# A change to a kernel

A Trainium2 kernel in raw Bass. Each change is traced through the code before it is run; then its result is given, and at the end why.

## The inputs

From the reference program:

~~~python
kernel_name = 'mk_metaformer_d1_conv_nchw128_r2_7d71d3'
_drawn_inputs = setup_inputs
def setup_inputs(seed: int=0):
    np.random.seed(seed)
    _w = jnp.asarray
    def _rec_inputs():
        import jax
        import jax.numpy as jnp
        _gk = jax.random.key(seed)
        x = 7.22e-05 + 1 * jax.random.normal(jax.random.fold_in(_gk, 1), (16, 64, 32, 32), jnp.float32)
        return x
    x = _rec_inputs()
    def _L0_conv_setup():
        import jax, jax.numpy as jnp
        import numpy as np
        from jax import lax
        def _conv2d_nchw(x, w, pad_h):
            return lax.conv_general_dilated(x, w, window_strides=(1, 1), padding=((pad_h, pad_h), (0, 0)), dimension_numbers=('NCHW', 'OIHW', 'NCHW'))
        key = jax.random.key(seed)
        ks = jax.random.split(key, 7)
        B, C, S, W = (16, 64, 32, 32)
        NH = 64
        return {'image': jax.random.normal(ks[0], (B, C, S, W), dtype=jnp.float32), 'w_itos': jax.random.normal(ks[1], (4 * NH, C, 3, 1), dtype=jnp.float32) * 0.05, 'b_itos': jax.random.normal(ks[2], (4 * NH,), dtype=jnp.float32) * 0.05, 'w_stos': jax.random.normal(ks[3], (4 * NH, NH, 3, 1), dtype=jnp.float32) * 0.05, 'b_stos': jax.random.normal(ks[4], (4 * NH,), dtype=jnp.float32) * 0.05, 'h0': jax.random.normal(ks[5], (NH, W, 1), dtype=jnp.float32), 'c0': jax.random.normal(ks[6], (NH, W, 1), dtype=jnp.float32)}
    _L0_conv_all = _L0_conv_setup()
    _L0_conv_in = {k: v for k, v in _L0_conv_all.items() if k in ('w_itos', 'b_itos', 'w_stos', 'b_stos', 'h0', 'c0')}
    del _L0_conv_all
    def _L0_ffn_setup():
        import jax, jax.numpy as jnp
        import numpy as np
        B, S, D, E, H, O, K = (256, 1024, 64, 32, 256, 64, 8)
        key = jax.random.key(seed)
        k0, k1, k2, k3 = jax.random.split(key, 4)
        x = jax.random.normal(k0, (B, S, D), dtype=jnp.float32)
        gate_w = jax.random.normal(k1, (E, D), dtype=jnp.float32) * (1.0 / np.sqrt(D))
        gate_b = jnp.zeros((E,), dtype=jnp.float32)
        weight1 = jax.random.uniform(k2, (E, D + 1, H), dtype=jnp.float32, minval=-1.0, maxval=1.0) * (1.0 / np.sqrt(D + 1))
        weight2 = jax.random.uniform(k3, (E, H + 1, O), dtype=jnp.float32, minval=-1.0, maxval=1.0) * (1.0 / np.sqrt(H + 1))
        return {'x': x, 'gate_w': gate_w, 'gate_b': gate_b, 'weight1': weight1, 'weight2': weight2}
    _L0_ffn_all = _L0_ffn_setup()
    _L0_ffn_in = {k: v for k, v in _L0_ffn_all.items() if k in ('gate_w', 'gate_b', 'weight1', 'weight2')}
    del _L0_ffn_all
    return {'x': x, 'L0_conv_w_itos': _L0_conv_in['w_itos'], 'L0_conv_b_itos': _L0_conv_in['b_itos'], 'L0_conv_w_stos': _L0_conv_in['w_stos'], 'L0_conv_b_stos': _L0_conv_in['b_stos'], 'L0_conv_h0': _L0_conv_in['h0'], 'L0_conv_c0': _L0_conv_in['c0'], 'L0_ffn_gate_w': _L0_ffn_in['gate_w'], 'L0_ffn_gate_b': _L0_ffn_in['gate_b'], 'L0_ffn_weight1': _L0_ffn_in['weight1'], 'L0_ffn_weight2': _L0_ffn_in['weight2']}
def setup_inputs(seed=0):
    import zlib
    import numpy as np
    out = dict(_drawn_inputs(seed))
    spreads = {'L0_ffn_gate_b': (0.0, 0.1)}
    factors = {'L0_conv_b_stos': 3.137,
     'L0_ffn_gate_w': 8.0,
     'L0_ffn_weight1': 8.0,
     'L0_ffn_weight2': 8.0}
    for name, (base, spread) in spreads.items():
        noise = np.random.default_rng([zlib.crc32(name.encode()), seed]).standard_normal(out[name].shape)
        drawn = base * np.exp(spread * noise) if base else spread * noise
        out[name] = jnp.asarray(drawn.astype(out[name].dtype))
    for name, factor in factors.items():
        out[name] = (out[name] * factor).astype(out[name].dtype)
    return out
~~~

## The kernel

This version passes the check below. Parts that the changes do not touch are left out, as marked.

~~~python
from contextlib import ExitStack
import concourse.bass as bass
from concourse import mybir
F32 = mybir.dt.float32
F16 = mybir.dt.float16
ACT = mybir.ActivationFunctionType
ALU = mybir.AluOpType
AX = mybir.AxisListType
B, C, S, W = 16, 64, 32, 32
E, K, H = 32, 8, 256
NB = B // 2
HALF_E = E // 2
COLS = NB * W
RT = 4
TOK = RT * W
NT = S // RT
NG = NB // 2
QUAD = 4
GATES = 4 * C
LAST = S - 1
GATE_ORDER = (3, 2, 0, 1)
O, F, I, G = range(4)
# ... lines 23 to 25 left out
N_TAPS = len(W_TAPS)
# ... lines 27 to 32 left out
DMA = 16
FIRST_PARTS = slice(0, 256), slice(256, 512), slice(512, 1024)
LOAD_STEPS = (1, 2), (1, 2), (1, 2), (1, 2), (1, 2), (1, 2), (0, 1, 2, 3), (0, 1, 2)
LAST_R = slice(0, 4), slice(4, 8), slice(8, 16)
# ... lines 37 to 40 left out
def half(h):
    return slice(C * h, C * h + C)
# ... lines 43 to 45 left out
def metaformer(nc, x, w_itos, b_itos, w_stos, b_stos, h0, c0, gate_w, gate_b, w1, w2, out, scratch0, scratch1):
    ctx = ExitStack()
    with ctx:
        def sb(name, shape, dt=F32):
            return ctx.enter_context(nc.sbuf_tensor(name, shape, dt))
        def sem(name):
            return ctx.enter_context(nc.semaphore(name))
        ident = sb("ident", [128, 128])
# ... lines 54 to 57 left out
        c_first = sb("c_first", [128, W])
        w_stack = sb("w_stack", [128, 2, N_TAPS, 128])
        w_hi = sb("w_hi", [128, N_TAPS, GATES], F16)
        w_lo = sb("w_lo", [128, N_TAPS, GATES], F16)
        b_rows = sb("b_rows", [4, 2, 2 * C])
        bias = sb("bias", [128, 4])
        gw_rows = sb("gw_rows", [2 * E, 2 * C])
        gw_mean = sb("gw_mean", [2 * E, 1])
        gw = sb("gw", [128, 2 * E])
        gbias = sb("gbias", [128, 1])
# ... lines 68 to 77 stand in the diff
        r0 = sb("r0", [128, 2, B])
        r0t = sb("r0t", [B, 2, TOK])
        rb_xr = sb("rb_xr", [128, 2, NB * TOK])
        rb = rb_xr[:, 0, :].rearrange("p (b t) -> p b t", b=NB)
        xr = rb_xr[:, 1, :].rearrange("p (s b w) -> p s b w", s=RT, b=NB)
        x_split = sb("x_split", [128, 2, 2, RT * COLS], F16)
        x_hi, x_lo = ([x_split[:, p, m, :].rearrange("p (s c) -> p s c", s=RT) for p in range(2)] for m in range(2))
        h_hi = [sb(f"h_hi{p}", [128, NB, PAD], F16) for p in range(2)]
        h_lo = [sb(f"h_lo{p}", [128, NB, PAD], F16) for p in range(2)]
        sg_i = sb("sg_i", [128, COLS])
        h32 = sb("h32", [128, 2, COLS])
        cell = sb("cell", [128, 2, COLS])
        fc = sb("fc", [128, COLS])
        xtok = sb("xtok", [128, NT, B, C])
        st1 = sb("st1", [128, B, BN])
        v1 = sb("v1", [128, 4, B])
        r1 = sb("r1", [128, 2, B])
        r1t = sb("r1t", [B, TOK])
        rbf = sb("rbf", [128, NG, TOK])
        lgr = sb("lgr", [128, 2, NG, TOK])
        lg = sb("lg", [128, NG, NT, TOK])
        cands = sb("cands", [128, NG, 2 * K])
        top = sb("top", [128, NG, K])
        top_e = sb("top_e", [128, NG, K])
        gb_max = sb("gb_max", [128, NG])
        gb_sub = sb("gb_sub", [128, NG])
        esum = sb("esum", [128, NG])
        rsum = sb("rsum", [128, NG])
        pooled = sb("pooled", [128, NG, C])
        pmean = sb("pmean", [128, NG])
        tail_room = sb("tail_room", [128, NG * NT * TOK])
        exps = [tail_room[:, NT * TOK * g:NT * TOK * g + NT * TOK] for g in range(NG)]
# ... lines 110 to 121 stand in the diff
        ps_t = psum[4:6]
        ps_lg, ps_r, ps_ig = psum[6], psum[6], psum[7][:, 0:COLS]
        W_BANKS, W_READY = (0, 0, 1, 2, 2), (2, 2, 3, 5, 5)
        PICK_BANKS = psum[4:6] + psum[0:2]
        RB_BANKS = psum[1], psum[3], psum[7], psum[0]
        POOL_BANKS = psum[6], psum[3], psum[7], psum[2]
# ... lines 128 to 140 stand in the diff
        s_gate_centered = sem("s_gate_centered")
        s_gate_turned = sem("s_gate_turned")
        s_gate_kept = sem("s_gate_kept")
        s_raw_logits = sem("s_raw_logits")
        s_rsum = sem("s_rsum")
        s_w_sum = sem("s_w_sum")
        s_w_mean = sem("s_w_mean")
        s_x_weights = sem("s_x_weights")
        s_w_turned = sem("s_w_turned")
# ... lines 150 to 198 left out
        s_scaled_logits = sem("s_scaled_logits")
        s_last_logits = sem("s_last_logits")
        s_last_h = sem("s_last_h")
        s_last_x1 = sem("s_last_x1")
        s_gelu_table = sem("s_gelu_table")
        s_exp_table = sem("s_exp_table")
        s_early = sem("s_early")
        s_top = sem("s_top")
        s_sub = sem("s_sub")
# ... lines 208 to 214 stand in the diff
        s_picks_kept = sem("s_picks_kept")
        s_pooled = sem("s_pooled")
        s_centered = sem("s_centered")
        s_pooled_turned = sem("s_pooled_turned")
# ... lines 219 to 234 stand in the diff
        block = ctx.enter_context(nc.Block())
        @block.sync
        def _(q):
            def load_x(u, halves):
                for h in halves:
                    q.dma_start(xc[half(h), :, u, :], x_cm[h, :, :, u * TOK:u * TOK + TOK]).then_inc(s_x[u], DMA)
            def load_experts(n):
                m = n // 2
                some = slice(E // 8 * m, E // 8 * m + E // 8)
                if n % 2 == 0:
                    q.dma_start(w1s[half(m // 2 % 2), E // 4 * (m // 4) + E // 8 * (m % 2):][:, 0:E // 8, :],
                                w1[some, 0:C, :].rearrange("e c h -> c e h")).then_inc(s_expert_w_in, DMA)
                else:
                    q.dma_start(w2s[:, some, :, :], w2[some, 0:H, :].rearrange("e (j k) o -> j e k o", k=2)) \
                        .then_inc(s_expert_w_in, DMA)
            def spread_r0(u):
# ... lines 251 to 254 left out
                for h in range(2):
                    q.dma_start(rb[half(h), :, :], scratch0[u % 2].rearrange("(b h) t -> h b t", h=2)[h]
                                .partition_broadcast(C)).then_inc(s_rb_in, DMA)
            def spread_r1(u):
                q.wait_ge(s_r1_kept, u + 1)
                wait(q, s_rbf_in, QUAD * DMA * u)
# ... lines 261 to 263 left out
                r_g = scratch1.rearrange("(g q) t -> q g t", q=QUAD)
                for k in range(QUAD):
                    q.dma_start(rbf[E * k:E * k + E, :, :], r_g[k].partition_broadcast(E)).then_inc(s_rbf_in, DMA)
# ... lines 267 to 271 left out
            for h in range(2):
                q.dma_start(h_first[half(h), :], h0.rearrange("c w one -> c (w one)")).then_inc(s_init_in, DMA)
                q.dma_start(c_first[half(h), :], c0.rearrange("c w one -> c (w one)")).then_inc(s_init_in, DMA)
            for h in range(2):
                for n, b in enumerate((b_itos, b_stos)):
                    q.dma_start(b_rows[:, n, half(h)], b.rearrange("(g c) -> g c", c=C)).then_inc(s_bias_in, DMA)
            load_x(2, (0, 1))
            q.wait_ge(s_gate_zeroed, 1)
            for h in range(2):
# ... lines 281 to 289 stand in the diff
            for t in range(NT):
                if t > 1:
                    spread_r1(t - 2)
                for i in LOAD_STEPS[t]:
                    q.wait_ge(s_h32, RT * t + i + 1)
                    if t < 4:
                        load_x(4 + t, (i - LOAD_STEPS[t][0],))
                    else:
                        load_experts(piece)
# ... lines 299 to 304 stand in the diff
            for n, part in enumerate(FIRST_PARTS):
                q.wait_ge(s_y_sum, n + 1)
                q.dma_start(out_cm[0, :, 0, part], ys[0][half(0), part]).then_inc(s_out[0], DMA)
            for b in range(1, NB):
                q.wait_ge(s_y_sum, 2 * b + 3)
                q.dma_start(out_cm[0, :, b, :], ys[b][half(0), :]).then_inc(s_out[0], DMA)
            for h in range(2):
                q.wait_ge(s_out[h], (NB + 2) * DMA)
        @block.gpsimd
        def _(p):
            p.memset(gw_rows[:, :], 0.0).then_inc(s_gate_zeroed, 1)
            p.memset(ident[:, :], 0.0).then_inc(s_const, 1)
            p.wait_ge(s_const, 1)
            p.affine_select(out=ident[:, :], in_=ident[:, :], compare_op=ALU.not_equal, fill=1.0,
# ... lines 319 to 325 left out
            def residual(t, i):
# ... lines 327 to 329 left out
                p.tensor_tensor(here, here, h32[:, i % 2, :].rearrange("p (b w) -> p b w", w=W), ALU.add) \
                    .then_inc(s_x1, 1)
            def scale_rows(u, k):
                p.wait_ge(s_rb_in, 2 * DMA * u)
                p.wait_ge(s_x_lo, 2 * u + k - 1)
                toks = slice(2 * W * k, 2 * W * k + 2 * W)
                p.tensor_tensor(xr[:, 2 * k:2 * k + 2, :, :], xc[:, :, u, toks].rearrange("p b (s w) -> p s b w", w=W),
                                rb[:, :, toks].rearrange("p b (s w) -> p s b w", w=W), ALU.mult).then_inc(s_xr, 1)
            def lo_of_x(u, k):
                p.wait_ge(s_x_hi, 2 * u + k + 1)
                rows = slice(2 * k, 2 * k + 2)
                p.tensor_tensor(x_lo[u % 2][:, rows, :], xr[:, rows, :, :].rearrange("p s b w -> p s (b w)"),
                                x_hi[u % 2][:, rows, :], ALU.subtract).then_inc(s_x_lo, 1)
# ... lines 343 to 353 left out
            def scale_tokens(u, k):
                p.wait_ge(s_r1, u + 1)
                p.wait_ge(s_xtok, 2 * u + 2)
                here = xtok[:, u, 8 * k:8 * k + 8, :]
                p.tensor_tensor(here, here, r1[:, u % 2, 8 * k:8 * k + 8].unsqueeze(2).to_broadcast([128, 8, C]),
                                ALU.mult).then_inc(s_xtok_scaled, 1)
            p.wait_ge(s_const, 3)
            for k in range(2):
                p.wait_ge(s_x_var, 4 * k + 4)
                part = slice(8 * k, 8 * k + 8)
                p.tensor_tensor(r0[:, 0, part], v0[:, 3, part], pow_exp[:, part], ALU.pow).then_inc(s_r0, 1)
            p.wait_ge(s_bias_in, 4 * DMA)
            p.tensor_tensor(b_rows[:, 0, :], b_rows[:, 0, :], b_rows[:, 1, :], ALU.add).then_inc(s_bias_sum, 1)
            p.wait_ge(s_bias_sum, 1)
            p.wait_ge(s_init_in, 4 * DMA)
            p.tensor_copy(cell[:, 0, :].rearrange("p (b w) -> p b w", w=W),
                          c_first[:, :].unsqueeze(1).to_broadcast([128, NB, W])).then_inc(s_first_cell, 1)
            p.wait_ge(s_h_hi, 1)
            p.tensor_tensor(h_lo[0][:, :, 1:W + 1], h_first[:, :].unsqueeze(1).to_broadcast([128, NB, W]),
# ... lines 373 to 375 left out
            for t in range(NT):
# ... lines 377 to 393 left out
                    residual(t, 2)
                    if t + 1 < NT:
                        lo_of_x(t + 1, 0)
                if t > 0:
                    rsqrt1(t - 1)
                if t + 1 < NT:
                    residual(t, 3)
                    lo_of_x(t + 1, 1)
                if t > 0:
# ... lines 403 to 409 stand in the diff
            for k in range(2):
                p.wait_ge(s_r1, NT + 1 + k)
                scale_tokens(NT - 1, k)
            p.wait_ge(s_marked, 2)
            tokens = lg[:, 1, :, :].rearrange("p t k -> p (t k)")
            p.tensor_tensor(tokens, tokens, exps[1], ALU.subtract).then_inc(s_pick[1], 1)
        @block.scalar
        def _(a):
            def hi_of_x0():
                for k in range(2):
                    a.wait_ge(s_x0_turned, k + 1)
                    a.activation(x_hi[0][:, :, 4 * W * k:4 * W * k + 4 * W].rearrange("p s (b w) -> p s b w", w=W),
                                 ps_t[k][:, :].rearrange("p (b s w) -> p s b w", s=RT, w=W), ACT.Copy) \
                        .then_inc(s_x_hi, 1)
            def hi_of_x(u, k):
                a.wait_ge(s_xr, 2 * (u - 1) + k + 1)
                rows = slice(2 * k, 2 * k + 2)
                a.activation(x_hi[u % 2][:, rows, :], xr[:, rows, :, :].rearrange("p s b w -> p s (b w)"), ACT.Copy) \
                    .then_inc(s_x_hi, 1)
            def hi_part(slot, par):
                a.activation(h_hi[par][:, :, 1:W + 1], h32[:, slot, :].rearrange("p (b w) -> p b w", w=W), ACT.Copy) \
                    .then_inc(s_h_hi, 1)
            def step(n):
# ... lines 433 to 435 left out
                if n == LAST:
                    a.activation(pmean[:, :], pow_exp[:, 0:NG], ACT.Exp).then_inc(s_exp_table, 1)
# ... lines 438 to 453 left out
            def keep_tokens(u):
                for k in range(2):
                    a.wait_ge(s_x1_turned, 2 * u + k + 1)
                    a.activation(xtok[:, u, 8 * k:8 * k + 8, :].rearrange("p b c -> p (b c)"), ps_t[k][:, :], ACT.Copy) \
                        .then_inc(s_xtok, 1)
            def keep_r0t(u):
                a.wait_ge(s_r0_turned, u)
                wait(a, s_r0_stored, DMA * (u - 2))
                a.activation(r0t[:, u % 2, :], ps_r[0:B, 0:TOK], ACT.Copy).then_inc(s_r0_kept, 1)
            def keep_r1t(u):
                a.wait_ge(s_r1_turned, u + 1)
                wait(a, s_r1_stored, DMA * u)
                a.activation(r1t[:, :], ps_r[0:B, 0:TOK], ACT.Copy).then_inc(s_r1_kept, 1)
            def keep_logits(u):
                a.wait_ge(s_logits, u + 1)
                a.activation(lgr[:, u % 2, :, :].rearrange("p g t -> p (g t)"), ps_lg[:, :], ACT.Copy) \
# ... lines 470 to 475 left out
            a.activation(pmean[:, :], pow_exp[:, 0:NG], ACT.Sigmoid).then_inc(s_table, 1)
            a.wait_ge(s_conv_w_in, 4 * DMA)
            for m in range(2):
                for tap in range(2):
                    a.activation(w_stack[:, m, tap, 0:C], w_rows[:, m, 0, tap:3 * C:3], ACT.Identity,
                                 accum_out=w_sum[:, m, tap:tap + 1]).then_inc(s_w_sum, 1)
            a.wait_ge(s_w_sum, 4)
            a.activation(w_mean[:, :, :], w_sum[:, :, :], ACT.Copy, scale=-1.0 / C).then_inc(s_w_mean, 1)
            a.wait_ge(s_w_mean, 1)
            for n in X_TAPS:
                tap = W_TAPS[n][1]
                for m in range(2):
                    a.activation(w_stack[:, m, n, 0:C], w_rows[:, m, 0, tap:3 * C:3], ACT.Identity,
                                 bias=w_mean[:, m, tap:tap + 1]).then_inc(s_x_weights, 1)
            def hi_of_weights(n):
                a.wait_ge(s_w_turned, W_READY[n])
                a.activation(w_hi[:, n, :], ps_weights(n), ACT.Copy).then_inc(s_w_hi, 1)
# ... lines 493 to 496 left out
            a.activation(h_hi[0][:, :, 1:W + 1], h_first[:, :].unsqueeze(1).to_broadcast([128, NB, W]), ACT.Copy) \
# ... lines 498 to 502 left out
            a.activation(bias[:, :], pre[G][:, 0:4], ACT.Copy).then_inc(s_bias_kept, 1)
            a.wait_ge(s_bias_kept, 1)
            for t in range(NT):
# ... lines 506 to 512 left out
                if 0 < t and t + 2 < NT:
                    keep_r0t(t + 2)
                if t == 0:
                    hi_of_x(1, 0)
                elif t + 1 < NT:
                    hi_of_x(t + 1, 1)
                else:
                    keep_logits(NT - 2)
                step(RT * t + 3)
                if t == 0:
# ... lines 523 to 529 stand in the diff
            keep_tokens(NT - 1)
            def exponentials(g):
                a.wait_ge(s_top, 2 * g + 2)
                a.activation(gb_max[:, g:g + 1], top[:, g, 0:1], ACT.Identity, bias=gbias[:, :]).then_inc(s_sub, 1)
                a.wait_ge(s_sub, 2 * g + 1)
                a.activation(gb_sub[:, g:g + 1], gb_max[:, g:g + 1], ACT.Identity, bias=gbias[:, :], scale=-1.0) \
                    .then_inc(s_sub, 1)
                a.wait_ge(s_sub, 2 * g + 2)
                tokens = lg[:, g, :, :].rearrange("p t k -> p (t k)")
                a.activation(tokens if g == 1 else exps[g], tokens, ACT.Exp, bias=gb_sub[:, g:g + 1],
# ... lines 540 to 542 left out
            def keep_picks(g):
                if g > 1:
                    a.wait_ge(s_pooled, g - 1)
                for k in range(2):
                    a.wait_ge(s_picks_turned, 2 * g + k + 1)
                    a.activation(pick_t[:, g % 2, 4 * k:4 * k + 4, :].rearrange("p t e -> p (t e)"),
                                 PICK_BANKS[2 * (g % 2) + k][:, :], ACT.Copy).then_inc(s_picks_kept, 1)
            exponentials(0)
            exponentials(1)
            keep_picks(0)
            exponentials(2)
            exponentials(3)
            for g in range(1, NG):
                keep_picks(g)
# ... lines 557 to 575 stand in the diff
            for b in range(1, NB):
                a.wait_ge(s_y_sum, 2 * b + 3)
                a.dma_start(out_cm[1, :, b, :], ys[b][half(1), :]).then_inc(s_out[1], DMA)
        @block.vector
        def _(v):
            def variances(st, var, s_var, done, eps):
                v.tensor_tensor(var[:, 0, :], st[:, :, 1], st[:, :, 4], ALU.subtract).then_inc(s_var, 1)
                v.scalar_tensor_tensor(var[:, 1, :], st[:, :, 2], C * eps, st[:, :, 5], ALU.add, ALU.add) \
                    .then_inc(s_var, 1)
                v.wait_ge(s_var, done + 1)
# ... lines 586 to 588 left out
                v.scalar_tensor_tensor(var[:, 3, :], var[:, 1, :], 1.0 / C, var[:, 2, :], ALU.mult, ALU.add) \
                    .then_inc(s_var, 1)
            def stats0(u, banks, k, a=0, z=8):
                v.wait_ge(s_x_turned, 2 * u + k + 1)
                for b in range(a, z):
                    ins = v.bn_stats(st0[:, u % 2, 8 * k + b, :], banks[k][:, C * b:C * b + C])
                if z == 8:
                    ins.then_inc(s_x_stats, 1)
# ... lines 597 to 600 left out
            def scale_tokens0(k):
                v.wait_ge(s_r0, k + 1)
                v.tensor_tensor(xtok[:, 0, 8 * k:8 * k + 8, :], ps_t[k][:, :].rearrange("p (b c) -> p b c", c=C),
                                r0[:, 0, 8 * k:8 * k + 8].unsqueeze(2).to_broadcast([128, 8, C]), ALU.mult) \
                    .then_inc(s_x0_scaled, 1)
            def lo_of_x0(k):
                v.wait_ge(s_x_hi, k + 1)
                cols = slice(4 * W * k, 4 * W * k + 4 * W)
                v.tensor_tensor(x_lo[0][:, :, cols].rearrange("p s (b w) -> p s b w", w=W),
                                ps_t[k][:, :].rearrange("p (b s w) -> p s b w", s=RT, w=W),
                                x_hi[0][:, :, cols].rearrange("p s (b w) -> p s b w", w=W), ALU.subtract) \
                    .then_inc(s_x_lo, 1)
            def lo_part(n, slot, par):
                v.wait_ge(s_h_hi, n + 2)
                v.tensor_tensor(h_lo[par][:, :, 1:W + 1], h32[:, slot, :].rearrange("p (b w) -> p b w", w=W),
                                h_hi[par][:, :, 1:W + 1], ALU.subtract).then_inc(s_h_lo, 1)
            def new_state(n):
# ... lines 618 to 622 left out
                v.tensor_tensor(h32[:, par, :], cell[:, par, :], pre[O][:, 0:COLS], ALU.mult).then_inc(s_h32, 1)
            def new_cell(n):
# ... lines 625 to 627 left out
                for h in range(2):
                    v.tensor_tensor(ps_ig[half(h), :], sg_i[half(1 - h), :], pre[G][half(1 - h), 0:COLS], ALU.mult) \
# ... lines 630 to 634 left out
                v.tensor_tensor(cell[:, 1 - par, :], ps_ig, fc[:, :], ALU.add).then_inc(s_cell, 1)
# ... lines 636 to 638 left out
            def stats1(u, a, b):
                v.wait_ge(s_xtok, 2 * u + 2)
                for k in range(a, b):
                    ins = v.bn_stats(st1[:, k, :], xtok[:, u, k, :])
                if b == B:
                    ins.then_inc(s_x1_stats, 1)
# ... lines 645 to 648 left out
            def scale_logits(u):
                v.wait_ge(s_logits, u + 1)
                v.wait_ge(s_rbf_in, QUAD * DMA * (u + 1))
                v.tensor_tensor(lg[:, :, u, :], ps_lg[:, :].rearrange("p (g t) -> p g t", t=TOK), rbf[:, :, :],
# ... lines 653 to 656 left out
            for k in range(2):
                stats0(0, ps_t, k)
                v.wait_ge(s_x_stats, k + 1)
                part = slice(8 * k, 8 * k + 8)
                variances(st0[:, 0, part, :], v0[:, :, part], s_x_var, 4 * k, EPS_CONV)
            scale_tokens0(0)
            for n in H_TAPS[0:2]:
                lo_of_weights(n)
            scale_tokens0(1)
            for n in X_TAPS:
                lo_of_weights(n)
            lo_of_x0(0)
            lo_of_weights(H_TAPS[2])
            lo_of_x0(1)
            for k in range(2):
# ... lines 672 to 678 stand in the diff
                v.wait_ge(s_gate_centered, 2)
                for h in range(2):
                    blk = gw_rows[E * h:E * h + E, C * h:C * h + C]
                    v.tensor_scalar(blk, blk, gw_mean[E * h:E * h + E, :], None, ALU.subtract) \
                        .then_inc(s_gate_centered, 1)
# ... lines 684 to 690 stand in the diff
                    variances0(2)
                if i == 0 and 0 < t and u - 1 < NT:
                    variances0(u - 1)
                if i == 1 and t > 0:
                    stats1(t - 1, 8, 12)
                if i == 2 and t > 0:
                    variances1(t - 1, t)
                if i == 3 and u < NT:
                    stats0(u, ps_t, 1, 0, 4)
# ... lines 700 to 733 left out
            v.tensor_tensor(here, here, pre[O][:, 0:COLS].rearrange("p (b w) -> p b w", w=W), ALU.add) \
                .then_inc(s_last_x1, 1)
            best_early(NG - 1)
            wait(v, s_r1, NT - 1)
            for k in range(2):
                v.wait_ge(s_x1_turned, 2 * NT - 1 + k)
                for b in range(8):
                    ins = v.bn_stats(st1[:, 8 * k + b, :], ps_t[k][:, C * b:C * b + C])
                ins.then_inc(s_x1_stats, 1)
                v.wait_ge(s_x1_stats, NT + k)
                part = slice(8 * k, 8 * k + 8)
# ... lines 745 to 747 left out
            def best(g):
                v.wait_ge(s_r1_spread, g + 1)
                v.tensor_tensor(lg[:, g, NT - 2:NT, :], lgr[:, :, g, :],
# ... lines 751 to 771 left out
            v.wait_ge(s_early, NG)
# ... lines 773 to 781 left out
            mark(3)
            pick(3)
            v.wait_ge(s_rsum, NG)
            for g in range(NG):
                v.wait_ge(s_pooled, g + 1)
                v.tensor_scalar(pooled[:, g, :], POOL_BANKS[g][:, 0:C], rsum[:, g:g + 1], None, ALU.mult) \
                    .then_inc(s_centered, 1)
                v.wait_ge(s_centered, 3 * g + 1)
                v.tensor_reduce(pmean[:, g:g + 1], pooled[:, g, :], AX.X, ALU.add).then_inc(s_centered, 1)
# ... lines 791 to 807 stand in the diff
                                rsum[:, a:z].unsqueeze(2).to_broadcast([128, z - a, C]), ALU.mult).then_inc(s_o_n, 1)
            for n in range(2):
                v.wait_ge(s_y, n + 1)
                part = FIRST_PARTS[n]
                v.tensor_tensor(ys[0][:, part], Y_BANKS[6 - 6 * n][:, part], xc[:, 0, 2 * n:2 * n + 2, :].rearrange("p t k -> p (t k)"),
                                ALU.add).then_inc(s_y_sum, 1)
            for n in range(1, 2 * NB):
                b, k = n // 2, n % 2
                g, m = b // 2, b % 2
                done = 4 * g + 2 * k + m
                v.wait_ge(s_y, done + 2)
                v.tensor_tensor(ys[b][:, 512 * k:512 * k + 512], Y_BANKS[done % 8][:, :],
                                xc[:, b, 4 * k:4 * k + 4, :].rearrange("p t k -> p (t k)"), ALU.add).then_inc(s_y_sum, 1)
        @block.tensor
        def _(pe):
            def turn(out_, in_, rows):
                return pe.transpose(out_, in_, ident[0:rows, 0:rows])
            def products(gates, passes, first, s_done=None):
                for m, (w, tap, data) in enumerate(passes):
                    for gate in gates:
                        for h in range(2):
                            to = half(1 - h) if gate in SWAPPED else half(h)
                            ins = pe.matmul(pre[gate][to, 0:COLS], w[half(h), tap, C * GATE_ORDER[gate]:][:, 0:C],
                                            data[half(h)], start=first and m == 0,
                                            stop=s_done is not None and m == len(passes) - 1)
                        if s_done is not None and m == len(passes) - 1:
                            ins.then_inc(s_done[gate], 1)
# ... lines 835 to 857 left out
            def turn_in(banks, image):
                for k in range(2):
                    for b in range(4):
                        ins = turn(banks[k][:, 128 * b:128 * b + 128], image(4 * k + b), 128)
                    ins.then_inc(s_x_turned, 1)
            def turn_r0(u):
                pe.wait_ge(s_r0, u + 2)
                turn(ps_r[0:B, 0:TOK], r0[:, u % 2, :], 128).then_inc(s_r0_turned, 1)
            def turn_x1(u):
# ... lines 867 to 870 left out
                for k in range(2):
                    pe.wait_ge(s_x_stats, min(2 * (u + AHEAD) + k + 1, 2 * NT))
                    for b in range(4):
                        ins = turn(ps_t[k][:, 128 * b:128 * b + 128], xc[:, 4 * k + b, u, :], 128)
                    ins.then_inc(s_x1_turned, 1)
            def logits(u):
# ... lines 877 to 880 left out
                for j in range(2):
                    ins = pe.matmul(ps_lg[C * j:C * j + C, :], gw[:, :], xc[:, j::2, u, :], start=True, stop=True)
                ins.then_inc(s_logits, 1)
            def turn_r1(u):
                pe.wait_ge(s_r1, u + 1)
                turn(ps_r[0:B, 0:TOK], r1[:, u % 2, :], 128).then_inc(s_r1_turned, 1)
# ... lines 887 to 897 left out
                if i == 3 and t == 0:
                    pe.wait_ge(s_r0_kept, 1)
                    turn_r0(2)
            def between(t, i):
                if i == 0 and t == 0:
                    pe.wait_ge(s_x[2], 2 * DMA)
                    turn_in(ps_t, lambda b: xc[:, b, 2, :])
                if i == 0 and t > 0:
                    turn_x1(t - 1)
# ... lines 907 to 914 stand in the diff
                if i == 2 and t == NT - 1:
                    logits(NT - 2)
                if i == 2 and t + AHEAD < NT:
                    wait(pe, s_xtok, 2 * t)
                    pe.wait_ge(s_x_stats, 2 * (t + AHEAD))
                    pe.wait_ge(s_x[t + AHEAD], 2 * DMA)
# ... lines 921 to 927 stand in the diff
                    wait(pe, s_scaled_logits, t - 1)
                    turn_r0(t + 2)
            pe.wait_ge(s_const, 2)
            for k in range(2):
                pe.wait_ge(s_x0_in[k], 2 * DMA)
                for b in range(4):
                    ins = turn(ps_t[k][:, 128 * b:128 * b + 128], xc[:, 4 * k + b, 0, :], 128)
                ins.then_inc(s_x_turned, 1)
            def turn_weights(n):
                w, tap = W_TAPS[n]
                for m in range(2):
                    rows = w_rows[:, m, 1, tap:3 * C:3] if w else w_stack[:, m, n, 0:C]
                    for d in range(2):
                        ins = pe.matmul(ps_weights(n)[half(d), 128 * m:128 * m + 128], rows, ident[:, :], start=True, stop=True)
                ins.then_inc(s_w_turned, 1)
            def turn_x0(k):
                pe.wait_ge(s_x0_scaled, k + 1)
                for b in range(4):
                    ins = turn(ps_t[k][:, 128 * b:128 * b + 128],
                               xtok[:, 0, 8 * k + 2 * b:8 * k + 2 * b + 2, :].rearrange("p b c -> p (b c)"), 128)
                ins.then_inc(s_x0_turned, 1)
# ... lines 949 to 956 left out
            turn_in(psum[6:8], lambda b: xc[:, b, 1, :])
            turn_x0(1)
            pe.wait_ge(s_bias_sum, 1)
            turn(pre[G][:, 0:4], b_rows[:, 0, :], 4).then_inc(s_bias_turned, 1)
# ... lines 961 to 980 left out
            def spread(g, u):
                for q in range(QUAD):
                    c = QUAD * g + q
                    ins = pe.matmul(RB_BANKS[g][E * q:E * q + E, TOK * (u % 2):TOK * (u % 2) + TOK],
                                    r1[:, u % 2, c:c + 1].to_broadcast([128, E]), ident[:, :], start=True, stop=True)
                return ins
            def stay_busy(count):
                for _ in range(count):
                    turn(IDLE_BANK[:, 0:128], ident[:, :], 128)
            pe.wait_ge(s_cell, LAST)
            pe.wait_ge(s_r1, NT - 1)
            for g in range(NG):
                spread(g, NT - 2)
            for g in range(NG):
# ... lines 995 to 998 left out
            def turn_picks(g):
                pe.wait_ge(s_pick[g], 1)
                if g == 1:
                    pe.wait_ge(s_last_logits, NG)
                wait(pe, s_picks_kept, 2 * (g - 1))
                for k in range(2):
                    for m in range(4):
                        ins = turn(PICK_BANKS[2 * (g % 2) + k][:, 128 * m:128 * m + 128], lg[:, g, 4 * k + m, :], 128)
                    ins.then_inc(s_picks_turned, 1)
            def pool(g):
                pe.wait_ge(s_picks_kept, 2 * g + 2)
                pe.wait_ge(s_xtok_scaled, 2 * NT)
                for m in range(NT):
                    for k in range(QUAD):
                        ins = pe.matmul(POOL_BANKS[g][E * k:E * k + E, 0:C], pick_t[:, g % 2, m, E * k:E * k + E],
                                        xtok[:, m, QUAD * g + k, :], start=m == 0,
                                        stop=m == NT - 1)
                ins.then_inc(s_pooled, 1)
            turn_picks(0)
            stay_busy(7)
            pool(0)
            stay_busy(7)
            turn_picks(1)
            turn_picks(2)
            pool(1)
# ... lines 1024 to 1036 stand in the diff
                pe.wait_ge(s_centered, 3 * g + 3)
# ... lines 1038 to 1080 stand in the diff
                if k == 0 and g < 2:
                    pe.wait_ge(s_o_n, g + 1)
                if n >= 8:
                    pe.wait_ge(s_y_sum, 4 * g - 4 + k)
                for m in range(2):
                    if n + m == 6:
                        pe.wait_ge(s_y_sum, 1)
                    for part in (slice(0, 2), slice(2, 4)) if n + m == 0 else (slice(0, 4),):
                        bank = Y_BANKS[(n + m) % 8 if part.stop == 4 else 6]
                        for h in range(2):
                            rows = slice(C * m + E * h, C * m + E * h + E)
                            ins = pe.matmul(bank[half(h), TOK * part.start:TOK * part.stop], o_n[rows, g, :],
                                            lg[rows, g, 4 * k:4 * k + 4, :][:, part, :].rearrange("p t k -> p (t k)"),
                                            start=True, stop=True)
                        ins.then_inc(s_y, 1)
_INS = ["x", "L0_conv_w_itos", "L0_conv_b_itos", "L0_conv_w_stos", "L0_conv_b_stos", "L0_conv_h0", "L0_conv_c0",
        "L0_ffn_gate_w", "L0_ffn_gate_b", "L0_ffn_weight1", "L0_ffn_weight2"]
def kernel(**inputs):
# ... lines 1099 to 1107 left out
    args.append(nc.dram_tensor("out", (B, C, S, W), F32, kind="ExternalOutput").ap())
    args.append(nc.dram_tensor("scratch0", (2, B, TOK), F32, kind="Internal").ap())
    args.append(nc.dram_tensor("scratch1", (B, TOK), F32, kind="Internal").ap())
# ... lines 1111 to 1113 left out
~~~

## The check

Each version is built for the chip and then run in the instruction-level simulator with its race detector on. The run must end, and the outputs must be finite and agree with the reference within bounds. A version can fail by a data race, a semaphore race, a deadlock, NaN or inf, wrong values, a read of memory that it has not written, or a refusal by the build. The simulator fills memory that was never written with NaN and refuses most reads of bytes that still belong to an earlier tile. The race detector takes semaphore waits and drains, with what follows from them, as order. Queue order serves between TensorE's matmuls and transposes, except in the row-tile case below; on another engine it does not order a compute instruction's write after an earlier compute instruction's read, whatever the distance. It also counts as data races, when nothing orders them, two engines on one PSUM bank and 32-partition quadrant, reads included; two matmuls from different row tiles of one tiling mode into one bank and quadrant; and two Pool instructions in which different Q7 cores both read or both write the same 16 partitions, the cores being counted from each operand's start partition. A wait on an engine's compute instruction covers its earlier compute instructions. Most reads of SBUF or PSUM bytes last written under another tensor's name are refused, padding included.

## Change 1, to the kernel above

~~~diff
--- before.py
+++ after.py
@@ -68,10 +68,10 @@
         pow_exp = sb("pow_exp", [128, B])
         w1s = sb("w1s", [128, HALF_E, H])
         b1_rows = sb("b1_rows", [128, H])
-        row_expert = sb("row_expert", [128, E // 4, E])
+        row_expert = sb("row_expert", [128, E // 4, B])
         w2s = sb("w2s", [128, E, 2, C])
-        b2_rows = sb("b2_rows", [E, C])
-        b2 = sb("b2", [C, E])
+        b2_rows = sb("b2_rows", [128, C])
+        ident2 = sb("ident2", [128, C])
         xc = sb("xc", [128, NB, NT, TOK])
         st0 = sb("st0", [128, 2, B, BN])
         v0 = sb("v0", [128, 4, B])
@@ -110,12 +110,11 @@
         marked = x_split[:, :, :, :].rearrange("p a m k -> p (a m k)").bitcast(F32).rearrange("p (g k) -> p g k", g=2)
         ys = [tail_room[:, NT * TOK * b:NT * TOK * b + NT * TOK] for b in range(4)] + \
             [xtok[:, 2 + b, :, :].rearrange("p b c -> p (b c)") for b in range(4)]
-        hid = xtok[:, 0:2, :, :].rearrange("p a b c -> p (a b c)").rearrange("p (q h) -> p q h", h=H)
-        hid_t = rb_xr[:, :, :].rearrange("p a (q k j) -> p (a q) k j", k=2, j=128)
+        hid_t = xtok[:, 0, :, :].rearrange("p b c -> p (b c)").rearrange("p (g k n i) -> p g k n i", g=4, k=2, i=B)
         pick_t = rb_xr[:, :, :].rearrange("p a (t e) -> p a t e", e=128)
-        pool_t = w_stack[:, :, :, :].rearrange("p a n k -> p (a n k)")[:, 0:HALF_E * E].rearrange("p (e i) -> p e i", i=E)
-        o_img = h32[:, :, :].rearrange("p a k -> p (a k)")
-        o_t = lgr[0:C, 0, :, :].rearrange("p g (i e) -> p (g i) e", e=E)
+        w_room = w_stack[:, :, :, :].rearrange("p a n k -> p (a n k)")
+        pool_t = w_room[:, 0:HALF_E * B].rearrange("p (e i) -> p e i", i=B)
+        o_t = w_room[:, HALF_E * B:HALF_E * B + B * E].rearrange("p (i e) -> p i e", e=E)
         o_n = sg_i[:, :].rearrange("p (g c) -> p g c", c=C)
         psum = [ctx.enter_context(nc.psum_tensor(f"ps{i}", [128, 512], F32)) for i in range(8)]
         pre = psum[0:4]
@@ -128,13 +127,14 @@
         IDLE_BANK = psum[2]
         PT_BANK = psum[6]
         HID_BANKS = psum[0:2] + psum[4:6]
-        HT_BANKS = psum[2:4] + psum[6:8]
-        O_BANKS, OT_BANKS, OB_BANK = psum[0:2], psum[4:6], psum[0]
+        O_BANKS, OB_BANK = psum[2:4], psum[0]
         Y_BANKS = psum[6:8] + psum[2:4] + [psum[1]] + psum[4:6] + [psum[0]]
+        def turned_pool(r):
+            return PT_BANK[0:C, :].rearrange("p (i a r n) -> p r a n i", a=2, r=2, n=E // 4)[:, r, :, :, :]
         def ps_weights(n):
             return psum[W_BANKS[n]][:, GATES * (n % 2 if n < 2 else (n - 3) % 2 if n > 2 else 0):][:, 0:GATES]
         s_const = sem("s_const")
-        s_pool_room = sem("s_pool_room")
+        s_o_room = sem("s_o_room")
         s_conv_w_in = sem("s_conv_w_in")
         s_gate_w_in = sem("s_gate_w_in")
         s_bias_kept = sem("s_bias_kept")
@@ -208,7 +208,7 @@
         s_exp = sem("s_exp")
         s_top_e = sem("s_top_e")
         s_marked = sem("s_marked")
-        s_b1_in = sem("s_b1_in")
+        s_b_in = sem("s_b_in")
         s_row_expert = sem("s_row_expert")
         s_pick = [sem(f"s_pick{g}") for g in range(NG)]
         s_picks_turned = sem("s_picks_turned")
@@ -219,16 +219,12 @@
         s_pool_t = sem("s_pool_t")
         s_hidden = sem("s_hidden")
         s_gelu = sem("s_gelu")
-        s_hid_turned = sem("s_hid_turned")
-        s_hid_t = sem("s_hid_t")
-        s_o_turned = sem("s_o_turned")
+        s_o = sem("s_o")
         s_o_t = sem("s_o_t")
         s_o_blocks = sem("s_o_blocks")
         s_o_n = sem("s_o_n")
         s_y = sem("s_y")
         s_y_sum = sem("s_y_sum")
-        s_o_img = sem("s_o_img")
-        s_o_img_kept = sem("s_o_img_kept")
         s_out = [sem(f"s_out{h}") for h in range(2)]
         x_cm = x.rearrange("(a b) c s w -> a c b (s w)", a=2)
         out_cm = out.rearrange("(a b) c s w -> a c b (s w)", a=2)
@@ -281,9 +277,6 @@
                 q.dma_start(gw_rows[E * h:E * h + E, C * h:C * h + C], gate_w).then_inc(s_gate_w_in, DMA)
             for k in range(QUAD):
                 q.dma_start(gbias[E * k:E * k + E, :], gate_b.unsqueeze(1)).then_inc(s_gate_w_in, DMA)
-            q.dma_start(b2_rows[:, :], w2[:, H, :]).then_inc(s_gate_w_in, DMA)
-            for k in range(4):
-                q.dma_start(b1_rows[E * k:E * k + E // 4, :], w1[E // 4 * k:E // 4 * k + E // 4, C, :]).then_inc(s_b1_in, DMA)
             load_x(3, (0, 1))
             spread_r0(1)
             piece = 0
@@ -299,6 +292,9 @@
                         piece += 1
                 if t + 2 < NT:
                     spread_r0(t + 2)
+            for k in range(4):
+                q.dma_start(b1_rows[E * k:E * k + E // 4, :], w1[E // 4 * k:E // 4 * k + E // 4, C, :]).then_inc(s_b_in, DMA)
+                q.dma_start(b2_rows[E * k:E * k + E // 4, :], w2[E // 4 * k:E // 4 * k + E // 4, H, :]).then_inc(s_b_in, DMA)
             for n in range(piece, 16):
                 wait(q, s_top, 2 * (n - piece))
                 load_experts(n)
@@ -403,7 +399,8 @@
                     scale_tokens(t - 1, 0)
                     scale_tokens(t - 1, 1)
                 else:
-                    p.memset(pool_t[:, :, :], 0.0).then_inc(s_pool_room, 1)
+                    p.memset(o_t[:, :, :], 0.0).then_inc(s_o_room, 1)
+                    p.tensor_tensor(ident2[:, :], ident[:, 0:C], ident[:, C:2 * C], ALU.add).then_inc(s_o_room, 1)
             for n, part in enumerate(LAST_R):
                 p.wait_ge(s_x1_var, 4 * NT + (0 if n < 2 else 4))
                 p.tensor_tensor(r1[:, (NT - 1) % 2, part], v1[:, 3, part], pow_exp[:, part], ALU.pow).then_inc(s_r1, 1)
@@ -523,7 +520,7 @@
                     hi_of_x(1, 1)
             for k in range(4):
                 rows = slice(E * k, E * k + E)
-                a.activation(row_expert[rows, :, :], ident[rows, E * k:E * k + E // 4].unsqueeze(2).to_broadcast([E, E // 4, E]),
+                a.activation(row_expert[rows, :, :], ident[rows, E * k:E * k + E // 4].unsqueeze(2).to_broadcast([E, E // 4, B]),
                              ACT.Copy).then_inc(s_row_expert, 1)
             keep_logits(NT - 1)
             a.wait_ge(s_x1_stats, NT + 1)
@@ -557,19 +554,12 @@
             a.wait_ge(s_rsum, NG)
             a.activation(gb_max[:, :], rsum[:, :], ACT.Gelu).then_inc(s_gelu_table, 1)
             a.wait_ge(s_pooled_turned, 1)
-            a.wait_ge(s_pool_room, 1)
-            for r in range(2):
-                a.activation(pool_t[half(r), :, 0:B].rearrange("p (a n) i -> p a n i", a=2),
-                             PT_BANK[0:C, :].rearrange("p (i a r n) -> p r a n i", a=2, r=2, n=E // 4)[:, r, :, :, :],
-                             ACT.Copy).then_inc(s_pool_t, 1)
+            a.activation(pool_t[half(0), :, :].rearrange("p (a n) i -> p a n i", a=2), turned_pool(0), ACT.Copy) \
+                .then_inc(s_pool_t, 1)
             for k in range(4):
-                a.wait_ge(s_hidden, k + 1)
-                a.activation(hid[:, 2 * k:2 * k + 2, :].rearrange("p q h -> p (q h)"), HID_BANKS[k][:, :], ACT.Gelu) \
+                a.wait_ge(s_hidden, k // 2 + 1)
+                a.activation(hid_t[:, k, :, :, :].rearrange("p k n i -> p (k n i)"), HID_BANKS[k][:, 0:H], ACT.Gelu) \
                     .then_inc(s_gelu, 1)
-            for m in range(2):
-                a.wait_ge(s_o_img, m + 1)
-                a.activation(o_img[:, 4 * C * m:4 * C * m + 4 * C], O_BANKS[m][:, 0:4 * C], ACT.Copy) \
-                    .then_inc(s_o_img_kept, 1)
             for n, part in enumerate(FIRST_PARTS):
                 a.wait_ge(s_y_sum, n + 1)
                 a.dma_start(out_cm[1, :, 0, part], ys[0][half(1), part]).then_inc(s_out[1], DMA)
@@ -672,7 +662,7 @@
                 stats0(1, psum[6:8], k)
             variances0(1)
             def center_gate():
-                v.wait_ge(s_gate_w_in, (2 + QUAD + 1) * DMA)
+                v.wait_ge(s_gate_w_in, (2 + QUAD) * DMA)
                 v.tensor_reduce(gw_mean[:, :], gw_rows[:, :], AX.X, ALU.add).then_inc(s_gate_centered, 1)
                 v.wait_ge(s_gate_centered, 1)
                 v.tensor_scalar(gw_mean[:, :], gw_mean[:, :], 1.0 / C, None, ALU.mult).then_inc(s_gate_centered, 1)
@@ -684,7 +674,6 @@
             def keep_gate():
                 v.wait_ge(s_gate_turned, 1)
                 v.tensor_copy(gw[:, :], ps_lg[:, 256:256 + 2 * E]).then_inc(s_gate_kept, 1)
-                v.tensor_copy(b2[:, :], ps_lg[0:C, 384:384 + E]).then_inc(s_gate_kept, 1)
             def between(t, i):
                 u = t + AHEAD
                 if i == 2 and t == 0:
@@ -791,17 +780,13 @@
                 v.wait_ge(s_centered, 3 * g + 2)
                 v.scalar_tensor_tensor(pooled[:, g, :], pmean[:, g:g + 1].to_broadcast([128, C]), -1.0 / C,
                                        pooled[:, g, :], ALU.mult, ALU.add).then_inc(s_centered, 1)
+            v.wait_ge(s_pooled_turned, 1)
+            v.tensor_copy(pool_t[half(1), :, :].rearrange("p (a n) i -> p a n i", a=2), turned_pool(1)).then_inc(s_pool_t, 1)
+            v.wait_ge(s_o_room, 2)
             for k in range(4):
-                v.wait_ge(s_hid_turned, k + 1)
-                v.tensor_copy(hid_t[:, 2 * k:2 * k + 2, :, :].rearrange("p q k j -> p (q k j)"), HT_BANKS[k][:, :]) \
-                    .then_inc(s_hid_t, 1)
-            for m in range(2):
-                v.wait_ge(s_o_turned, m + 1)
-                experts = slice(HALF_E * m, HALF_E * m + HALF_E)
-                v.tensor_tensor(o_t[:, :, experts].rearrange("p i (q j) -> p i q j", j=QUAD),
-                                OT_BANKS[m][0:C, :].rearrange("p (q j i) -> p i q j", q=4, j=QUAD)[:, 0:B, :, :],
-                                b2[:, experts].rearrange("p (q j) -> p q j", j=QUAD).unsqueeze(1)
-                                .to_broadcast([C, B, 4, QUAD]), ALU.add).then_inc(s_o_t, 1)
+                v.wait_ge(s_o, k + 1)
+                v.tensor_copy(o_t[half(k % 2), :, E // 4 * k:E // 4 * k + E // 4],
+                              O_BANKS[k // 2][half(k % 2), 0:128].rearrange("p (n i) -> p i n", i=B)).then_inc(s_o_t, 1)
             v.wait_ge(s_o_blocks, 1)
             for a, z in ((0, 1), (1, NG)):
                 v.tensor_tensor(o_n[:, a:z, :], OB_BANK[:, C * a:C * z].rearrange("p (g c) -> p g c", c=C),
@@ -907,8 +892,7 @@
                 if i == 3 and t == 0:
                     pe.wait_ge(s_r0_kept, 2)
                     pe.wait_ge(s_gate_centered, 4)
-                    turn(ps_lg[:, 256:256 + 2 * E], gw_rows[:, :], 2 * E)
-                    turn(ps_lg[0:C, 384:384 + E], b2_rows[:, :], E).then_inc(s_gate_turned, 1)
+                    turn(ps_lg[:, 256:256 + 2 * E], gw_rows[:, :], 2 * E).then_inc(s_gate_turned, 1)
                 if i == 1 and t > 1:
                     pe.wait_ge(s_r1_kept, t - 1)
                     logits(t - 2)
@@ -921,7 +905,7 @@
                     turn_in(ps_t, lambda b: xc[:, b, t + AHEAD, :])
                 if i == 2 and 0 < t and t + 2 < NT:
                     if t < 2:
-                        pe.wait_ge(s_gate_kept, 2)
+                        pe.wait_ge(s_gate_kept, 1)
                         pe.wait_ge(s_r0_kept, t + 1)
                     else:
                         pe.wait_ge(s_r1_kept, t - 1)
@@ -1024,13 +1008,18 @@
             turn_picks(3)
             pool(2)
             pool(3)
-            pe.wait_ge(s_b1_in, 4 * DMA)
+            pe.wait_ge(s_b_in, 8 * DMA)
             pe.wait_ge(s_row_expert, 4)
+            def columns(k):
+                return row_expert[E * k:E * k + E // 4, :, :].rearrange("p n i -> p (n i)")
             def first_bias(m):
                 for k in range(4):
-                    pe.matmul(HID_BANKS[k][:, H * m:H * m + H],
-                              row_expert[E * k:E * k + E // 4, QUAD * m:QUAD * m + QUAD, :].rearrange("p j i -> p (j i)"),
-                              b1_rows[E * k:E * k + E // 4, :], start=m == 0, stop=False)
+                    pe.matmul(HID_BANKS[k][:, 128 * m:128 * m + 128], b1_rows[E * k:E * k + E // 4, m::2], columns(k),
+                              start=m == 0, stop=False)
+            def second_bias():
+                for k in range(4):
+                    pe.matmul(O_BANKS[k // 2][half(k % 2), 0:128], b2_rows[E * k:E * k + E // 4, :], columns(k),
+                              start=True, stop=False)
             for g in range(NG):
                 if g == NG - 1:
                     first_bias(0)
@@ -1038,43 +1027,28 @@
                 ins = turn(PT_BANK[0:C, 128 * g:128 * g + 128], pooled[:, g, :], 128)
             ins.then_inc(s_pooled_turned, 1)
             first_bias(1)
+            second_bias()
             pe.wait_ge(s_expert_w_in, 16 * DMA)
             pe.wait_ge(s_pool_t, 2)
             for a in range(2):
-                for m in range(2):
-                    for r in range(2):
-                        k = 2 * a + r
-                        for j in range(QUAD):
-                            e = E // 4 * a + QUAD * m + j
-                            ins = pe.matmul(HID_BANKS[k][E * j:E * j + E, H * m:H * m + H], pool_t[half(r), e, :],
-                                            w1s[half(r), e, :], start=False, stop=m == 1)
-                        if m == 1:
-                            ins.then_inc(s_hidden, 1)
+                for n in range(E // 4):
+                    for m in range(2):
+                        for r in range(2):
+                            e = E // 4 * a + n
+                            ins = pe.matmul(HID_BANKS[2 * a + r][:, 128 * m + B * n:][:, 0:B], w1s[half(r), e, m::2],
+                                            pool_t[half(r), e, :], start=False, stop=n == E // 4 - 1 and m == 1)
+                ins.then_inc(s_hidden, 1)
             for k in range(4):
                 pe.wait_ge(s_gelu, k + 1)
-                for m in range(4):
-                    ins = turn(HT_BANKS[k][:, 128 * m:128 * m + 128],
-                               hid[:, 2 * k + m // 2, m % 2::2], 128)
-                ins.then_inc(s_hid_turned, 1)
-            for q in range(E // QUAD):
-                if q % 2 == 0:
-                    pe.wait_ge(s_hid_t, q // 2 + 1)
-                for k in range(2):
-                    for j in range(QUAD):
-                        ins = pe.matmul(O_BANKS[q // 4][E * j:E * j + E, C * (q % 4):C * (q % 4) + C],
-                                        hid_t[:, q, k, E * j:E * j + E], w2s[:, QUAD * q + j, k, :],
-                                        start=q % 4 + k == 0, stop=q % 4 == 3 and k == 1)
-                if q % 4 == 3:
-                    ins.then_inc(s_o_img, 1)
-            for m in range(2):
-                pe.wait_ge(s_o_img_kept, m + 1)
-                for q in range(4):
-                    ins = turn(OT_BANKS[m][0:C, 128 * q:128 * q + 128], o_img[:, C * (4 * m + q):][:, 0:C], 128)
-                ins.then_inc(s_o_turned, 1)
-            pe.wait_ge(s_o_t, 2)
+                for n in range(E // 4):
+                    for m in range(2):
+                        ins = pe.matmul(O_BANKS[k // 2][half(k % 2), B * n:B * n + B], w2s[:, E // 4 * k + n, m, :],
+                                        hid_t[:, k, m, n, :], start=False, stop=n == E // 4 - 1 and m == 1)
+                ins.then_inc(s_o, 1)
+            pe.wait_ge(s_o_t, 4)
             for g in range(NG):
-                ins = turn(OB_BANK[:, C * g:C * g + C],
-                           o_t[:, QUAD * g:QUAD * g + QUAD, :].rearrange("p i e -> p (i e)"), C)
+                ins = pe.matmul(OB_BANK[:, C * g:C * g + C], o_t[:, QUAD * g:QUAD * g + QUAD, :].rearrange("p i e -> p (i e)"),
+                                ident2[:, :], start=True, stop=True)
             ins.then_inc(s_o_blocks, 1)
             for n in range(0, 2 * NB, 2):
                 g, k = n // 4, n // 2 % 2
~~~

### Trace

1. Hunks in order.
- Buffers: `row_expert` narrows to [128, 8, 16]. `b2_rows` becomes [128, 64]. `b2` goes and `ident2` [128, 64] comes.
- Views: `hid` goes, `hid_t` moves to `xtok[:, 0]`, and `pool_t` and `o_t` share `w_room` over `w_stack`. `o_img` goes.
- Banks: `HT_BANKS` and `OT_BANKS` go, and `O_BANKS` becomes psum[2:4]. `turned_pool(r)` views `PT_BANK` (psum[6]).
- Semaphores: `s_o_room`, `s_b_in` and `s_o` arrive; six others leave.
- Sync: the b1 and b2 loads move after the step loop, eight DMAs on `s_b_in`.
- Pool: memset of `o_t` and the `ident2` add.
- Scalar: `row_expert` width, one `pool_t` copy, Gelu straight into `hid_t`.
- Vector: gate wait is 6*DMA, the b2 keep goes, the other `pool_t` copy arrives, and four `o_t` copies replace the old block.
- Tensor: one gate turn, `s_gate_kept` 1, transposed hidden and output products, `second_bias`, and a matmul with `ident2`.

2. Space and shapes. Per partition, `row_expert` shrinks by 512 bytes, `b2` by 128, and `ident2` adds 256, so there is no growth. `w_stack` holds 2*N_TAPS*128. With five entries in `W_BANKS` that is 1280 words, and `pool_t` takes 0:256 and `o_t` 256:768. `hid_t` is 4*2*8*16 = 1024 words, exactly `xtok[:, 0]`. All fit.

3. Counts. `s_gate_w_in` now gets 2 + 4 DMAs and Vector waits for 6*DMA. `s_b_in` gets 4*2 DMAs and PE waits for 8*DMA. `s_gate_kept` has one increment and is waited at 1. `s_pool_t` gets one from Scalar and one from Vector, waited at 2. `s_hidden` gets one per `a`; Scalar waits for 1, 1, 2, 2. `s_o` goes to 4, `s_o_t` to 4. None of these can hang by count.

4. Is the pool-to-hidden indexing right? `turned_pool(r)` splits the 512 columns as i = 16, a, r, n = 8, so expert = 16a + 8r + n. It lands at `pool_t[half(r), 8a + n]`. `load_experts` puts piece m at `half(m // 2 % 2)`, row 8*(m // 4) + 4*(m % 2): m = 0 gives experts 0 to 3, half 0, rows 0 to 3; m = 2 gives experts 8 to 11, half 1, rows 0 to 3; m = 7 gives experts 28 to 31, half 1, rows 12 to 15. This agrees. Bias rows 8k to 8k+7 at partitions 32k meet `row_expert` ones at n = j, and bank k = 2a + r covers the same experts.

5. Do the accumulation flags hold? `first_bias(0)` uses start=True on banks 0, 1, 4, 5 and clears each whole bank. `first_bias(1)` uses start=False on columns 128:256, whose bits are clear, so it overwrites. Expert products then add. In `second_bias`, k = 0 and 1 share psum[2] but on partitions 0:64 and 64:128, so each start clears only its own quadrants, and row tiles 0 and 32 never share a quadrant. The expert products put `half(r)` only into bank 2a + r, so no bank takes two row tiles of that mode.

6. Are the banks free when written? Banks 2 and 3 were `POOL_BANKS[3]` and `[1]`. PE passes `pe.wait_ge(s_centered, 3 * g + 3)` with g = 3 before `second_bias`, so Vector's reads are over. Banks 0, 1, 4, 5 were pick banks; `pool(3)` waited for `s_picks_kept` 8 before `first_bias(0)`. Bank 0 as `OB_BANK` follows `s_gelu` 4 and `s_o_t` 4. These writes are ordered.

7. `PT_BANK` readers. The last transpose posts `s_pooled_turned`. Scalar runs `a.wait_ge(s_pooled_turned, 1)` and then an activation from `turned_pool(0)`. Vector runs `v.wait_ge(s_pooled_turned, 1)` and then `v.tensor_copy(... turned_pool(1))`. Do the two touch one bank and quadrant? Both views start from `PT_BANK[0:C, :]`, that is psum[6], partitions 0 to 63, quadrants 0 and 1; r selects only different columns. The destinations differ, but the source bank does not.

8. Does anything order these two reads? Before its read Scalar waits for `s_rsum` and `s_pooled_turned`. Vector waits for `s_rsum`, `s_pooled`, its own `s_centered` values, and `s_pooled_turned`. Both increment `s_pool_t`, which only PE waits for. Vector's next waits, `s_o_room` and `s_o`, come after its read; Scalar's next, `s_hidden`, comes after its own. Neither read waits on the other's completion. The Trainium skill's PSUM page says that reads against reads by two engines on one bank and quadrant collide, disjoint columns included. The check counts it too. The removed code had Scalar do both copies, so it had no such pair. Only the release by one PE semaphore is common, and it makes them start together.

9. Remaining places. `o_t` is zeroed by Pool in full; Vector waits for `s_o_room` 2 and fills `half(k % 2)`, experts 8k to 8k+7. The unfilled half stays zero, and `ident2` adds the two halves in a 128-row contraction. `ident2` reaches PE through Vector's wait and `s_o_t`. `hid_t` over `xtok[:, 0]` is written after `s_hidden`, which follows all pooling matmuls on PE. Gelu output rows for `m::2` match `w2s[:, e, m, :]`, loaded as h = 2j + k.

10. Vector reads `O_BANKS[0]` lower half while PE writes its upper half: different quadrants. A copy from PSUM partitions 0:64 to SBUF 64:128 is legal in form; Scalar did the same move before. No refusal by the build shows.

11. Weighing: values, flags, counts and space all hold up. The one fault is the unordered pair of reads of psum[6], quadrants 0 and 1, by Scalar and Vector, present on every schedule since no semaphore path joins them. The forecast is that the race detector reports a PSUM bank conflict there.

Verdict before the run: it fails with a data race (chance of passing: 4 in 100).

### Result

The version failed with a data race.

~~~text
PsumBankConflict: PSUM bank conflict (core 0): Activation READ(ps6) and the earlier DVE READ(ps6) both use PSUM bank 6, partitions 0-31, and nothing orders them: the earlier instruction is DVE instruction #576 and engine Activation is only synchronized with DVE instructions through #575.
Prior Instruction I-2136 : DVE TensorCopy wait:S[s_pooled_turned]>=1 out=[dt.float32@w_stack_set+81920:[[1280, 64], [1, 256]]] in=[dt.float32@ps6_set+8:[[512, 64], [16, 2], [1, 8], [32, 16]]]  update:S[s_pool_t]++1
Current Instruction I-1040 : ACT Activation wait:S[s_pooled_turned]>=1 out=[dt.float32@w_stack_set:[[1280, 64], [1, 256]]] in=[dt.float32@ps6_set:[[512, 64], [16, 2], [1, 8], [32, 16]], 0, 1, 0] func=ActivationFunctionType.Copy  update:S[s_pool_t]++1
~~~

## Trying a fix

Steps 7 and 8 found it: DVE #576 reads `turned_pool(1)` and the Activation reads `turned_pool(0)`, both in ps6, released only by `s_pooled_turned`. Vector must wait for Scalar's `s_pool_t` increment; its own increment comes later, so the first count can only be Scalar's.

~~~diff
--- before.py
+++ after.py
@@ -782,4 +782,5 @@
                                        pooled[:, g, :], ALU.mult, ALU.add).then_inc(s_centered, 1)
             v.wait_ge(s_pooled_turned, 1)
+            v.wait_ge(s_pool_t, 1)
             v.tensor_copy(pool_t[half(1), :, :].rearrange("p (a n) i -> p a n i", a=2), turned_pool(1)).then_inc(s_pool_t, 1)
             v.wait_ge(s_o_room, 2)
~~~

Scalar's read of psum[6] completes before `s_pool_t` reaches 1, and only then does Vector read it. Scalar's copy waits for nothing that Vector posts later, so no cycle arises. Vector's own increment is ordered after the new wait, and PE still waits for 2. No count or space changes. The remaining risk is a fault in the new hidden and output products that the first stop hid; their flags, quadrants and waits appear sound. Chance of passing: 90 in 100.

The patched version passed the check.

The run confirms that with `v.wait_ge(s_pool_t, 1)` nothing else in the version fails the check; the patched version was not run on a chip. The patch cures the fault: the two reads of the bank must not overlap, and now they cannot. It gives up their overlap but keeps the change's split of the copies over two engines. Scalar could wait for Vector's copy instead, or make both copies itself.

## Why change 1 failed

The rule is in the check's text and in the Trainium skill's PSUM page: two engines on one bank and 32-partition quadrant collide, reads included. Before the change both copies stood in Scalar's queue. The PSUM page measured ScalarE-read with VectorE-read: error 1004 and mostly wrong read data. A chip run of the failing version (not run here) would be exposed whenever the copies overlap, which is likely, as one increment releases both.

The trace in hindsight. Steps 7 and 8 decided it. Step 1 is wrong where it says "six others leave": seven semaphores leave: `s_pool_room`, `s_b1_in`, `s_hid_turned`, `s_hid_t`, `s_o_turned`, `s_o_img` and `s_o_img_kept`. Nothing later rests on that count. Step 8 is also wrong to say that only the release by one PE semaphore is common: as it lists itself, both engines wait for `s_rsum` too, and that wait does not order the two reads either. The closing of step 5 holds: the 64-row expert products put one row tile into each hidden bank, and the bias matmuls, whose rows start at `E * k`, also put only one of theirs into each. Step 2 took N_TAPS as five from `W_BANKS`; the message's row of 1280 confirms it. The earlier use of psum[6] and the hidden `pick` lines were not needed. The first result settles the ordering doubt. The patched version keeps the flags, `hid_t`, `o_t` and `ident2` lines and passes, so those closings stand in the simulator.

To carry over. When a copy out of PSUM is split between Scalar and Vector, compare bank and 32-partition quadrant of the two reads, not their columns or destinations, and look for a chain of waits, direct or through another engine, from the completion of one read to the start of the other.
